# A change to a kernel

A Trainium2 kernel in raw Bass. Each change is traced through the code before it is run; then its result is given, and at the end why.

## The inputs

The reference program's inputs, by name, type and shape:

~~~text
x: float32 [8192, 128]
adj: int32 [8192, 8192]
L1_gnn_W: float32 [128, 128]
L1_gnn_a: float32 [256, 1]
L2_gnn_W: float32 [128, 128]
L2_gnn_a: float32 [256, 1]
L3_gnn_W: float32 [128, 128]
L3_gnn_a: float32 [256]
~~~

## The kernel

This version passes the check below. Parts that the changes do not touch are left out, as marked.

~~~python
from contextlib import ExitStack
import concourse.bass as bass
from concourse import mybir
F32 = mybir.dt.float32
BF16 = mybir.dt.bfloat16
FP8 = mybir.dt.float8e4
I32 = mybir.dt.int32
U32 = mybir.dt.uint32
U8 = mybir.dt.uint8
U16 = mybir.dt.uint16
ALU = mybir.AluOpType
ACT = mybir.ActivationFunctionType
AXX = mybir.AxisListType.X
# ... lines 14 to 16 left out
T = N // P
WORD = 16
WPG = P // WORD
COLS = 2 * WPG
# ... lines 21 to 36 left out
TC = CI // P
# ... lines 38 to 57 left out
S = N // W
# ... lines 59 to 73 left out
def hold(eng, sem, value):
    eng.wait_ge(sem, value)
    if not isinstance(value, int):
        eng.sem_inc(SPARE[0], 1)
# ... lines 78 to 93 left out
    def __init__(self, eng, sem, base=0):
        self.eng, self.sem, self.base, self.n = eng, sem, base, 0
    def did(self, ins):
        self.n += 1
        ins.then_inc(self.sem, 1)
    def settle(self):
        if self.base + self.n > 0:
            self.eng.wait_ge(self.sem, self.base + self.n)
    def do(self, ins):
        self.did(ins)
        self.settle()
class Count:
    def __init__(self, eng, sem, start=0):
        self.eng, self.sem, self.at, self.n = eng, sem, start, 0
    def wait(self, n=1):
# ... lines 109 to 111 left out
    def did(self, ins):
        self.n += 1
        ins.then_inc(self.sem, 1)
    def settle(self):
        n, self.n = self.n, 0
        self.wait(n)
    def do(self, ins):
        self.did(ins)
        self.settle()
class Tally:
    def __init__(self, eng, sem, start=0):
        self.eng, self.sem, self.n = eng, sem, 0
        self.reg = eng.alloc_register(f"tally_{sem.name}")
        eng.reg_mov(self.reg, start)
    def wait(self, n=1):
        self.eng.reg_add(self.reg, self.reg, n)
        hold(self.eng, self.sem, self.reg)
    def did(self, ins):
        self.n += 1
        ins.then_inc(self.sem, 1)
    def settle(self):
        n, self.n = self.n, 0
        self.wait(n)
    def do(self, ins):
        self.did(ins)
        self.settle()
def neighbour_max(nc, x, adj, mask_t, x_ext, nm, deg, consts, constants):
    ident_b, ident, powers, code_no, firsts, row_no, sel, found, due, stats = consts
    nohas = found
    with ExitStack() as ctx:
        sb = lambda n, s, d: ctx.enter_context(nc.sbuf_tensor(n, s, d))
        sem = SEMS[0]
        adjb = sb("adjb", [P, PIECES, PW], I32)
        stage = sb("stage", [P, 2, T, CI], FP8)
        lone = sb("lone", [P, 2, 2, CI], FP8)
        top = sb("top", [P, 2, CI], F32)
        merged = sb("merged", [P, CI], F32)
        ring = sb("ring", [P, SLOTS, F], F32)
        xs = sb("xs", [P, 3, T, F], BF16)
        codes = sb("codes", [P, NW], F32)
        opens = sb("opens", [P, T, WPG], F32)
        top_bit = sb("top_bit", [P, 1], F32)
        keys = sb("keys", [P, NW + (DEEP - 1) * MORE], F32)
        many = sb("many", [P, MORE], F32)
        many_no = sb("many_no", [P, MORE], I32)
        many_high = sb("many_high", [P, DEEP - 1, MORE], F32)
        srt = sb("srt", [P, SRT], F32)
        base = sb("base", [P, SRT], I32)
# ... lines 160 to 166 stand in the diff
        missed = sb("missed", [P, 1], F32)
        missed_all = sb("missed_all", [P, 1], F32)
        flag = sb("flag", [P, 1], I32)
        ones = sb("ones", [P, 1], BF16)
        tp = [ctx.enter_context(nc.psum_tensor(f"tp{i}", [P, TRB, P], BF16)) for i in range(2)]
        tally = ctx.enter_context(nc.psum_tensor("tally", [P, T, COLS], F32))
        first_ps = ctx.enter_context(nc.psum_tensor("first_ps", [P, 2, CI], F32))
        sums = ctx.enter_context(nc.psum_tensor("sums", [P, 2, CI], F32))
        cnt, code_ps, before = tally[:, :, COLS - 1], tally[:, :, 0:WPG], tally[:, :, WPG:COLS - 1]
        spare_sums = tally[:, :, :].rearrange("p t c -> p (t c)")[:, 0:2 * CI].rearrange("p (a n) -> p a n", a=2)
        sums_of = lambda n, lasts: spare_sums if lasts and n > TC * 2 and n % 2 else sums[:, :, :]
        turned_ps = tp[1][:, :, :].rearrange("p a b -> p (a b)").bitcast(F32)
        need_ps = tp[1][0:1, 0, 0:8].bitcast(F32)
        high = keys[:, 0:NW]
        low_half = adjb[:, :, :].bitcast(BF16).rearrange("p h (n two) -> p h n two", two=2)[:, :, :, 0]
        constants_on_pool, constants_on_vector, again = constants(merged)
        x_in = [sem(f"x_in{k}") for k in range(XQ)]
        sel_made = sem("sel_made")
        x_copied = sem("x_copied")
        x_back = sem("x_back")
        rows_step = sem("rows_step")
        x_added = sem("x_added")
        split = sem("split")
        low_ready = sem("low_ready")
        low_in = sem("low_in")
        adj_in = [sem(f"adj_in{h}") for h in range(PIECES)]
        transposed = sem("transposed")
        evacuated = sem("evacuated")
        stage_out = [sem("stage_out0"), sem("stage_out1")]
        counted = sem("counted")
# ... lines 197 to 202 stand in the diff
        need_summed = sem("need_summed")
        need_in = sem("need_in")
        sums_ready = sem("sums_ready")
        sums_used = sem("sums_used")
        top_turned = sem("top_turned")
        top_merged = sem("top_merged")
        top_used = sem("top_used")
        dve_step = sem("dve_step")
        side_step = sem("side_step")
        ring_step = sem("ring_step")
        idx_ready = sem("idx_ready")
        upper_free = sem("upper_free")
        lower_free = sem("lower_free")
        rest_free = sem("rest_free")
        gathered = sem("gathered")
        blanked = sem("blanked")
        rest_ready = sem("rest_ready")
        missed_ready = sem("missed_ready")
        missed_shared = sem("missed_shared")
        flag_ready = sem("flag_ready")
        fb_adj = sem("fb_adj")
        fb_adj_used = sem("fb_adj_used")
        fb_x = sem("fb_x")
        fb_step = sem("fb_step")
        nm_done = sem("nm_done")
        block = ctx.enter_context(nc.Block())
        lim = xs[:, :, :, :].rearrange("p k t f -> p (k t f)").bitcast(F32)[:, 0:N]
        FJ = 32
        xb = stage[:, 0, :, :].rearrange("p a b -> p (a b)").bitcast(F32)[:, 0:FJ * F]
        fb_rows = stage[:, 1, :, :].rearrange("p a b -> p (a b)").bitcast(I32)
        tmp = stage[:, 0, :, :].rearrange("p a b -> p (a b)").bitcast(F32)[:, FJ * F:2 * FJ * F]
        x_again = adjb[:, :, :].rearrange("p h n -> p (h n)").bitcast(F32).rearrange("p (t f) -> p t f", f=F)
# ... lines 235 to 237 left out
        def _(sp):
            for h in range(PIECES):
                sp.dma_start(adjb[:, h, :], adj[0:P, h * PW:(h + 1) * PW]).then_inc(adj_in[h], 16)
            def rows(t):
                for h in range(PIECES):
                    hold(sp, transposed, (t - 1) * 8 + (h + 1) * HT)
                    sp.dma_start(adjb[:, h, :], adj[bass.ds(t * P, P), h * PW:(h + 1) * PW]).then_inc(adj_in[h], 16)
# ... lines 245 to 255 left out
            with sp.If(more != 0):
                with sp.Fori(0, T) as t:
                    hold(sp, fb_adj_used, t + 1)
                    sp.dma_start(fb_rows, adj[bass.ds(t * P, P), :]).then_inc(fb_adj, 16)
                    with sp.Fori(0, N // FJ) as s:
                        hold(sp, fb_step, (t * (N // FJ) + s) * 3 + 1)
                        sp.dma_start(
                            xb, x[bass.ds(s * FJ, FJ), :].rearrange("j f -> (j f)").partition_broadcast(P),
                        ).then_inc(fb_x, 16)
        @block.gpsimd
        def _(pool):
# ... lines 267 to 287 left out
            def gather(k, first, number, done):
                for s in range(first, first + number):
                    pool.indirect_dma_start(ring[:, s, :], None, x_ext,
                                            bass.IndirectOffsetOnAxis(ap=idx[:, k, s:s + 1], axis=0)).then_inc(done, 16)
# ... lines 292 to 309 left out
                hold(pool, rest_free, t + 1)
                gather(k, FIRST[1], SIZES[1], low_in)
                pool.reg_add(extra.reg, extra.reg, 16 * SIZES[1])
                hold(pool, need_in, t + 1)
                for g in range(SURE, GROUPS):
                    rows = pool.value_load(need_i[0:1, k, g - SURE:g - SURE + 1], min_val=0, max_val=P)
                    with pool.If(rows != 0):
                        gather(k, FIRST[g], SIZES[g], low_in)
                        pool.reg_add(extra.reg, extra.reg, 16 * SIZES[g])
                    with pool.If(rows == 0):
                        nc.gpsimd.memset(ring[:, FIRST[g]:FIRST[g] + SIZES[g], :], -BIG).then_inc(blanked, 1)
                        pool.reg_add(blanks.reg, blanks.reg, 1)
            with pool.Fori(0, T // 2 - 1) as it:
                tile(it * 2, 0)
                tile(it * 2 + 1, 1)
            tile(T - 2, 0, False)
            tile(T - 1, 1, False)
            report()
            pool.wait_ge(x_back, 16)
            for quad in range(NC - 1):
                at = slice(quad * TC, (quad + 1) * TC)
                pool.wait_ge(rows_step, quad + 1)
                nc.gpsimd.tensor_tensor(out=nm[:, at, :], in0=nm[:, at, :], in1=x_again[:, at, :], op=ALU.add).then_inc(x_added, 1)
            pool.wait_ge(missed_ready, 1)
            nc.gpsimd.partition_all_reduce(missed_all[:, :], missed[:, :], P, bass.bass_isa.ReduceOp.max).then_inc(missed_shared, 1)
        @block.scalar
        def _(act):
            act.sem_inc(evacuated, 2)
            act.wait_ge(opens_free, 1)
            def lone_pair(p, b):
                hold(act, first_made, p + 1)
                nc.scalar.activation(lone[:, b, :, :], first_ps[:, :, :], ACT.Relu, saturate=False).then_inc(lone_made, 1)
# ... lines 342 to 349 stand in the diff
                                act.wait_ge(stage_out[q], quad * STORES * 16)
                        hold(act, transposed, t * 8 + e + 1)
                        nc.scalar.activation(stage[:, q, e * TRB:(e + 1) * TRB, k * P:(k + 1) * P],
                                             tp[e % 2][:, :, :].bitcast(U16), ACT.Sign, saturate=False).then_inc(evacuated, 1)
# ... lines 354 to 360 stand in the diff
            def store(quad, piece):
                if piece == 0:
                    act.wait_ge(evacuated, 2 + (quad + 1) * TC * 8)
                g = T // STORES
                rows = mask_t[quad, :, piece * g * CI:(piece + 1) * g * CI]
                act.dma_start(rows, stage[:, quad % 2, piece * g:(piece + 1) * g, :].rearrange("p a b -> p (a b)").bitcast(U8)).then_inc(stage_out[quad % 2], 16)
            for k in range(TC):
                phase(k, 0, k, needs=k >= 2, pairs=(-8, {8}) if k == TC - 1 else None, quad=0)
            for k in range(TC):
                phase(TC + k, 1, k, pairs=(8 * k, set(range(1, 9))), quad=0)
            for it in range(1, NC // 2):
                for q in range(2):
                    for k in range(TC):
                        phase((it * 2 + q) * TC + k, q, k, pairs=((it * 2 + q - 1) * 32 + 8 * k, set(range(1, 9))), quad=it)
            for k in range(TC):
                phase(T + k, 0, k, turn=False, needs=k < 2, pairs=((NC - 1) * 32 + 8 * k, set(range(1, 9 if k < TC - 1 else 8))))
            for q in range(2):
                act.wait_ge(stage_out[q], NC // 2 * STORES * 16)
            act.wait_ge(missed_shared, 1)
            nc.scalar.activation(flag[:, :], missed_all[:, :], ACT.Copy).then_inc(flag_ready, 1)
        @block.tensor
        def _(pe):
            pe.wait_ge(again, 5)
            def turn(t, e):
                if e % HT == 0:
                    hold(pe, adj_in[e // HT], (t + 1) * 16)
                pe.wait_ge(evacuated, t * 8 + e + 1)
                for i in range(TRB):
                    j = (e * TRB + i) * P
                    last = nc.tensor.transpose(tp[e % 2][:, i, :], low_half[:, j // PW, j % PW:j % PW + P], ident_b[:, :])
                last.then_inc(transposed, 1)
            def rows_in_need(s, k, turns):
                hold(pe, evacuated, (s + 2) * 8 + NEED_AT + 2 if turns else T * 8 + 2)
                hold(pe, need_made, s + 1)
                nc.tensor.matmul(need_ps, ones[:, :], need[:, k % 2, :], start=True, stop=True).then_inc(need_summed, 1)
            def count(q, k, e):
                for g in range(e * TRB, (e + 1) * TRB):
                    last = nc.tensor.matmul(tally[:, g, :], stage[:, q, g, k * P:(k + 1) * P], powers[:, :], start=True, stop=True)
                return last
            def firsts_of(p, q, n):
                hold(pe, lone_made, p)
                for a in range(2):
                    last = nc.tensor.matmul(first_ps[:, a, :], firsts[:, :], stage[:, q, 2 * n + a, :], start=True, stop=True)
                last.then_inc(first_made, 1)
            def sum_pair(p, b, n, lasts=False):
                hold(pe, lone_made, p + 1)
                if lasts and n == TC * 2 + 1:
                    pe.wait_ge(cnt_used, T + 1)
                hold(pe, sums_used, p if lasts and n > TC * 2 else p + 1)
                if p == 0:
                    pe.wait_ge(split, 5 * XQ)
                out = sums_of(n, lasts)
                for a in range(2):
                    for part_ in range(3):
                        last = nc.tensor.matmul(out[:, a, :], xs[:, part_, 2 * n + a, :], lone[:, b, a, :], start=(part_ == 0), stop=(part_ == 2))
                last.then_inc(sums_ready, 1)
            def turn_top(quad):
                hold(pe, top_merged, quad + 1)
                for k in range(TC):
                    last = nc.tensor.transpose(turned_ps[:, k * P:(k + 1) * P], merged[:, k * P:(k + 1) * P], ident[:, :])
# ... lines 421 to 431 stand in the diff
                            hold(pe, top_used, quad)
                        rows_in_need(t - 2, k, turns)
                    n = 8 * k + e
                    if quad is not None:
                        p = quad * 32 + n
                        if k == 0 and e == 0 and tops:
                            firsts_of(p + 1, 1 - q, n + 1)
                            sum_pair(p, n % 2, n)
                            hold(pe, evacuated, t * 8 + 2 if turns else T * 8 + 2)
                            turn_top(quad - 1)
                        else:
                            if n + 1 < 32:
                                firsts_of(p + 1, 1 - q, n + 1)
                            elif turns:
                                firsts_of(p + 1, q, 0)
                            sum_pair(p, n % 2, n, not turns)
                    elif k == TC - 1 and e == 7:
                        hold(pe, evacuated, t * 8 + 8 + 2)
# ... lines 450 to 455 stand in the diff
                        hold(pe, evacuated, t * 8 + COUNT_AT[e][-1] + 1 + 2)
                        for block_ in COUNT_AT[e]:
                            last = count(q, k, block_)
                        if e == 7:
                            last.then_inc(counted, 1)
            for k in range(TC):
                phase(k, 0, k, needs=k >= 2)
            for k in range(TC):
                phase(TC + k, 1, k, quad=0, tops=False)
            for it in range(1, NC // 2):
                for q in range(2):
                    for k in range(TC):
                        phase((it * 2 + q) * TC + k, q, k, quad=it * 2 + q - 1)
            for k in range(TC):
                phase(T + k, 0, k, turns=False, needs=k < 2, quad=NC - 1)
            turn_top(NC - 1)
        @block.vector
        def _(dve):
            constants_on_vector(dve)
            dve.sem_inc(sums_used, 1)
            dve.sem_inc(cnt_used, 1)
            steps = Steps(dve, dve_step)
            side = Steps(dve, side_step)
            tree = Steps(dve, ring_step)
            nc.vector.memset(top[:, 0, 0:F], -BIG).then_inc(low_ready, 1)
            steps.do(nc.vector.memset(ones[:, :], 1.0))
            steps.do(nc.vector.memset(opens[:, :, :], TOP_BIT))
            nc.vector.memset(top_bit[:, :], TOP_BIT).then_inc(opens_free, 1)
            steps.do(nc.vector.memset(need[:, :, :], 0.0))
            steps.do(nc.vector.memset(four[:, :], 4))
            steps.do(nc.vector.memset(exponents[:, :], EXPONENT))
            def split_quarter(i):
                at = slice(i * T // XQ, (i + 1) * T // XQ)
                dve.wait_ge(x_in[i], 16)
                for k in range(3):
                    nc.vector.tensor_copy(xs[:, k, at, :], nm[:, at, :]).then_inc(split, 1)
                    dve.wait_ge(split, 5 * i + 2 * k + 1)
                    if k < 2:
                        nc.vector.tensor_tensor(out=nm[:, at, :], in0=nm[:, at, :], in1=xs[:, k, at, :], op=ALU.subtract).then_inc(split, 1)
# ... lines 495 to 508 left out
            def into(s, first, second):
                tree.settle()
                one = lambda i: nm[:, bass.ds(s, 1), :] if i is None else ring[:, i:i + 1, :]
                return nc.vector.tensor_tensor(out=nm[:, bass.ds(s, 1), :], in0=one(first), in1=one(second), op=ALU.max)
            def merge(quad):
                hold(dve, sums_used, (quad + 1) * (T // 2) + 1)
                nc.vector.tensor_tensor(out=merged[:, :], in0=top[:, 0, :], in1=top[:, 1, :], op=ALU.max).then_inc(top_merged, 1)
            def take_top(quad):
                hold(dve, top_turned, quad + 1)
                tiles = nm[:, bass.ds(quad * TC, TC), :].rearrange("p k f -> p (k f)")
                nc.vector.tensor_tensor(out=tiles, in0=tiles, in1=turned_ps, op=ALU.max).then_inc(top_used, 1)
            rows_done = Steps(dve, rows_step)
            def lowest_of(quad):
                at = slice(quad * TC, (quad + 1) * TC)
                rows_done.did(nc.vector.tensor_reduce(lowest[:, at], nm[:, at, :], axis=AXX, op=ALU.min))
            def between(n):
                if n == LOWEST_AT:
                    dve.wait_ge(top_used, NC - 1)
                    dve.wait_ge(lower_free, T - TC + 1)
                    dve.wait_ge(rest_free, T - TC + 1)
                if LOWEST_AT <= n < LOWEST_AT + NC - 1:
                    lowest_of(n - LOWEST_AT)
            def row_statistics():
                rows_done.settle()
                dve.wait_ge(x_added, NC - 1)
                for t in range(T):
                    rows_done.did(nc.vector.bn_stats(bn[:, t, :], nm[:, t, :]))
                rows_done.settle()
                for t in range(T):
                    rows_done.did(nc.vector.bn_aggr(stats[:, t, :], bn[:, t, :]))
                rows_done.settle()
            def phase(t, k, extracts=True, finishes=True, quad=None, tops=True):
                s = t - 1
                old = t - 3
                h = HALF
                tops = tops and quad is not None and k == 0
                def bits(ap):
                    return ap.bitcast(I32)
                def step(e):
                    if quad is not None:
                        pair(quad * 32 + 8 * k + e, 8 * k + e, quad == NC - 1)
                    if quad == NC - 1:
                        between(8 * k + e)
                x, y = codes[:, :], many[:, :]
# ... lines 553 to 570 stand in the diff
                    hold(dve, upper_free, old + 2)
# ... lines 572 to 580 stand in the diff
                    side.settle()
                    nc.vector.tensor_tensor(out=by_group(x), in0=code_ps, in1=by_group(high), op=ALU.subtract).then_inc(cnt_used, 1)
                if finishes:
                    into(old, 0, 2).then_inc(lower_free, 1)
                if extracts:
                    hold(dve, cnt_used, s + 2)
                    steps.do(nc.vector.tensor_scalar(bits(high), bits(x), EXPONENT, None, ALU.bitwise_and))
                    steps.did(nc.vector.tensor_tensor(out=x, in0=x, in1=high, op=ALU.subtract))
                step(2)
                if extracts:
                    steps.settle()
                    steps.did(nc.vector.tensor_tensor(out=bits(x), in0=bits(x), in1=code_no[:, :], op=ALU.bitwise_or))
                    side.did(nc.vector.tensor_tensor(out=bits(high), in0=bits(high), in1=code_no[:, :], op=ALU.bitwise_or))
                    steps.settle()
                    steps.did(nc.vector.max(out=y, in_=x))
                step(3)
                if extracts:
                    steps.settle()
                    steps.did(nc.vector.tensor_scalar(many_no[:, :], bits(y), NW - 1, None, ALU.bitwise_and))
                if finishes:
                    hold(dve, rest_ready, old + 2)
                    tree.did(larger(h, h, h + h // 2, h // 2))
                if extracts:
                    steps.settle()
                    steps.did(nc.vector.tensor_tensor(out=bits(y), in0=bits(y), in1=many_no[:, :], op=ALU.bitwise_xor))
                if finishes:
                    tree.did(larger(h, h, h + h // 4, h // 4))
                for d in range(DEEP - 1):
                    if extracts:
                        steps.settle()
                        steps.did(nc.vector.tensor_tensor(out=bits(many_high[:, d, :]), in0=bits(y), in1=exponents[:, 0:1].to_broadcast([P, MORE]), op=ALU.bitwise_and))
                    if d == 0:
                        step(4)
# ... lines 614 to 617 left out
                    if extracts:
                        steps.settle()
                        if d + 1 < DEEP - 1:
                            steps.did(nc.vector.tensor_tensor(out=y, in0=y, in1=many_high[:, d, :], op=ALU.subtract))
# ... lines 622 to 625 left out
                if extracts:
                    later = keys[:, NW:NW + (DEEP - 1) * MORE].rearrange("p (d n) -> p d n", n=MORE)
                    steps.did(nc.vector.tensor_tensor(out=bits(later), in0=bits(many_high[:, :, :]), in1=many_no[:, :].unsqueeze(1).to_broadcast([P, DEEP - 1, MORE]), op=ALU.bitwise_or))
                    side.settle()
                    steps.settle()
                    steps.did(nc.vector.max(out=srt[:, 0:8], in_=keys[:, :]))
                step(5)
                for r in range(1, SRT // 8):
                    if extracts:
                        steps.settle()
                        steps.did(nc.vector.match_replace(out=keys[:, :], in_to_replace=srt[:, 8 * r - 8:8 * r], in_values=keys[:, :], imm_value=0.0))
                        steps.settle()
                        steps.did(nc.vector.max(out=srt[:, 8 * r:8 * r + 8], in_=keys[:, :]))
                    step(5 + r)
                if extracts:
                    steps.settle()
                    steps.did(nc.vector.scalar_tensor_tensor(out=base[:, :], in0=bits(srt[:, :]), scalar=NW - 1, in1=four[:, 0:1].to_broadcast([P, SRT]), op0=ALU.bitwise_and, op1=ALU.logical_shift_left))
                    side.did(nc.vector.scalar_tensor_tensor(out=pad[:, :], in0=srt[:, :], scalar=1.0, in1=row_no[:, 0:1].to_broadcast([P, SRT]), op0=ALU.is_lt, op1=ALU.mult))
                    nc.vector.tensor_scalar(need[:, (k + 1) % 2, 0:GROUPS - SURE], srt[:, FIRST[SURE]:FIRST[-1] + 1:SIZES[SURE]], 1.0, None, ALU.is_ge).then_inc(need_made, 1)
                    steps.settle()
                    steps.did(nc.vector.scalar_tensor_tensor(out=base[:, :], in0=bits(srt[:, :]), scalar=23, in1=base[:, :], op0=ALU.logical_shift_right, op1=ALU.bitwise_xor))
                    side.settle()
                    side.did(nc.vector.tensor_reduce(found[:, bass.ds(s, 1)], pad[:, 0:SLOTS], axis=AXX, op=ALU.add))
                    steps.settle()
                    nc.vector.tensor_tensor(out=idx[:, (k + 1) % 2, :], in0=pad[:, :], in1=base[:, :], op=ALU.max).then_inc(idx_ready, 1)
            for t in range(1, TC):
                phase(t, t, finishes=t >= 3)
                for i in SPLIT_BEHIND[t]:
                    split_quarter(i)
            dve.wait_ge(low_in, 16)
            for k in range(TC):
                phase(TC + k, k, quad=0, tops=False)
            for quad in range(2, NC):
                for k in range(TC):
                    phase(quad * TC + k, k, quad=quad - 1)
            for k in range(TC):
                phase(T + k, k, extracts=k < 1, finishes=k < 3, quad=NC - 1)
            merge(NC - 1)
            take_top(NC - 1)
# ... lines 665 to 670 stand in the diff
            rows_done.settle()
            dve.wait_ge(x_back, 16)
            last = slice(T - TC, T)
            rows_done.did(nc.vector.tensor_tensor(out=nm[:, last, :], in0=nm[:, last, :], in1=x_again[:, last, :], op=ALU.add))
            steps.do(nc.vector.scalar_tensor_tensor(out=lowest, in0=lowest, scalar=0.0, in1=deg[:, :], op0=ALU.is_le, op1=ALU.mult))
            steps.do(nc.vector.tensor_scalar(lowest, lowest, 1.0, None, ALU.min))
            steps.do(nc.vector.tensor_tensor(out=due[:, :], in0=due[:, :], in1=lowest, op=ALU.max))
            nc.vector.tensor_reduce(missed[:, :], due[:, :], axis=AXX, op=ALU.max).then_inc(missed_ready, 1)
            steps.do(nc.vector.tensor_scalar(nohas[:, :], deg[:, :], 0.0, None, ALU.is_equal))
            row_statistics()
            dve.wait_ge(flag_ready, 1)
            for q in range(2):
                dve.wait_ge(stage_out[q], NC // 2 * STORES * 16)
            more = dve.value_load(flag[0:1, 0:1], min_val=0, max_val=1)
            with dve.If(more != 0):
                dve.sem_inc(fb_adj_used, 1)
                dve.sem_inc(fb_step, 1)
                chunks = N // FJ
                with dve.Fori(0, T) as t:
                    hold(dve, fb_adj, (t + 1) * 16)
                    nc.vector.tensor_scalar(lim, fb_rows, 0.0, 2.0, ALU.not_equal, ALU.mult).then_inc(nm_done, 1)
                    hold(dve, nm_done, t * 3 + 1)
                    nc.vector.tensor_scalar(lim, lim, -1.0, BIG, ALU.add, ALU.mult).then_inc(nm_done, 1)
                    nc.vector.memset(ring[:, 0, :], -BIG).then_inc(nm_done, 1)
                    hold(dve, nm_done, t * 3 + 3)
                    with dve.Fori(0, chunks) as s:
                        n = (t * chunks + s) * 3 + 1
                        hold(dve, fb_x, (t * chunks + s + 1) * 16)
                        nc.vector.tensor_tensor(
                            out=tmp.rearrange("p (j f) -> p j f", f=F), in0=xb.rearrange("p (j f) -> p j f", f=F),
                            in1=lim[:, bass.ds(s * FJ, FJ)].unsqueeze(2).to_broadcast([P, FJ, F]), op=ALU.min).then_inc(fb_step, 1)
                        hold(dve, fb_step, n + 1)
                        nc.vector.tensor_reduce(ring[:, 1, :], tmp.rearrange("p (j f) -> p f j", f=F), axis=AXX, op=ALU.max).then_inc(fb_step, 1)
# ... lines 704 to 706 left out
                    nc.vector.tensor_copy(nm[:, bass.ds(t, 1), :].rearrange("p o f -> p (o f)"), ring[:, 0, :]).then_inc(fb_adj_used, 1)
                    hold(dve, fb_adj_used, t + 2)
                rows_done.did(nc.vector.tensor_scalar(lowest, nohas[:, :], -1.0, 1.0, ALU.mult, ALU.add))
# ... lines 710 to 712 left out
                rows_done.did(nc.vector.tensor_tensor(out=nm[:, :, :], in0=nm[:, :, :], in1=x_again, op=ALU.add))
                row_statistics()
def threshold_layer(nc, W1, a_src, a_dst, mask_t, xt_rows, X, stats, rstd, ident, sel):
    with ExitStack() as ctx:
        sb = lambda n, s, d: ctx.enter_context(nc.sbuf_tensor(f"{n}_1", s, d))
        sem = lambda n: SEMS[0](f"{n}_1")
# ... lines 719 to 745 left out
        with ExitStack() as pctx:
# ... lines 747 to 750 left out
            w_in, step, eps_made, rstd_made = sem("w_in"), sem("prep_step"), sem("eps_made"), sem("rstd_made")
# ... lines 752 to 770 left out
            def _(pool):
                pool.wait_ge(dm_sb, 1)
                nc.gpsimd.partition_all_reduce(D[:, :], dm[:, :], P, bass.bass_isa.ReduceOp.max).then_inc(d_all, 1)
# ... lines 774 to 811 left out
            def _(act):
                nc.scalar.preload_act_table_set(LN_EXP)
                act.wait_ge(eps_made, 1)
                nc.scalar.activation(rstd[:, :], stats[:, :, 1], ACT.Ln, bias=epsc[:, 0:1]).then_inc(rstd_made, 1)
                act.wait_ge(rstd_made, 1)
                nc.scalar.activation(rstd[:, :], rstd[:, :], ACT.Exp, scale=-0.5).then_inc(rstd_made, 1)
                for g in range(NG):
                    act.wait_ge(tr, g + 1)
                    nc.scalar.activation(XT[:, g * CI:(g + 1) * CI], banks[g % 4][:, :], ACT.Copy).then_inc(ev, 1)
# ... lines 821 to 826 left out
            def _(dve):
                s = Steps(dve, step)
                def normalise(g):
                    for t in range(g * NORM, (g + 1) * NORM):
                        last = nc.vector.tensor_scalar(X[:, t, :], X[:, t, :], stats[:, t, 0:1], rstd[:, t:t + 1], ALU.subtract, ALU.mult)
# ... lines 832 to 847 left out
                nc.vector.tensor_reduce(dm[:, :], sdh[:, :, 1], axis=AXX, op=ALU.max).then_inc(dm_sb, 1)
# ... lines 849 to 854 left out
                s.did(nc.vector.tensor_scalar(zcol[:, :], sdh[:, :, 0], D[:, 0:1], 0.0, ALU.add, ALU.max))
                s.settle()
                dve.sem_inc(nb_sb, 1)
                s.did(nc.vector.tensor_scalar(dd[:, :], sdh[:, :, 1], D[:, 0:1], None, ALU.subtract))
                s.did(nc.vector.tensor_scalar(ndd[:, :], sdh[:, :, 1], D[:, 0:1], -1.0, ALU.subtract, ALU.mult))
# ... lines 860 to 863 left out
                for src, to, first, times in ((B, kg, 0, SCALE), (G, km, 3, 1.0)):
                    s.do(nc.vector.tensor_scalar(rest[:, :], src[:, :], times, None, ALU.mult))
                    for k in range(3):
                        part = to[:, :, first + k]
                        s.do(nc.vector.tensor_copy(part, rest[:, :]))
                        if k < 2:
                            s.do(nc.vector.tensor_tensor(out=rest[:, :], in0=rest[:, :], in1=part, op=ALU.subtract))
# ... lines 871 to 928 left out
        def _(pool):
            for c in range(S):
# ... lines 931 to 937 left out
                nc.gpsimd.tensor_tensor(out=den[:, :], in0=den[:, :], in1=den3[:, :, 0], op=ALU.add).then_inc(den_made, 1)
# ... lines 939 to 941 left out
                nc.gpsimd.tensor_tensor(out=over[:, :], in0=logs[:, :], in1=zcol[:, col], op=ALU.add).then_inc(limit_step, 1)
# ... lines 943 to 945 left out
                nc.gpsimd.tensor_tensor(out=limit[:, :], in0=over[:, :], in1=logs[:, :], op=ALU.add).then_inc(limit_made, 1)
# ... lines 947 to 1030 left out
        def _(act):
            def take(c):
# ... lines 1033 to 1035 left out
                nc.scalar.activation(num[:, :, :], acc[:, :, :], ACT.Copy).then_inc(num_ready, 1)
            def rows_of(c):
# ... lines 1038 to 1040 left out
                nc.scalar.activation(qb[:, c % 2, :, :], row_ps[:, :, :], ACT.Copy).then_inc(z_made, 1)
            def signs(c, g):
# ... lines 1043 to 1047 left out
                for i in range(GT - (0 if c else 1 + g % 2)):
                    j = g * GT + i
                    nc.scalar.activation(above[:, n % AS, :, i, :], qb[:, c % 2, :, :], ACT.Sign, bias=nd[:, j:j + 1], scale=-1.0, saturate=False).then_inc(signs_made, 1)
            def keeps(c, g):
# ... lines 1052 to 1056 left out
                for i in range(GT - g % 2):
                    j = g * GT + i
                    nc.scalar.activation(u[:, n % US, :, i, :], ell[:, c % 2, :, :], ACT.Sign, bias=ndd[:, j:j + 1], saturate=False).then_inc(keeps_made, 1)
            def take_own(c):
# ... lines 1061 to 1063 left out
                nc.scalar.activation(hp[:, :, :].rearrange("p (h k) f -> p h (k f)", h=H), post_bank[:, :, :], ACT.Copy).then_inc(xw_made, 1)
# ... lines 1065 to 1067 left out
            def take_sums(c):
# ... lines 1069 to 1071 left out
                nc.scalar.activation(den7[:, :, :], den_ps[:, :, :], ACT.Copy).then_inc(den_sb, 1)
# ... lines 1073 to 1078 left out
            def logs_of(c):
# ... lines 1080 to 1083 left out
                nc.scalar.activation(den3[:, :, :].rearrange("p k n -> p (k n)"), row_ps[:, 0, 0:3 * KC], ACT.Copy).then_inc(den_taken, 1)
                act.wait_ge(den_made, 2 * c + 2)
                nc.scalar.activation(logs[:, :], den[:, :], ACT.Ln, bias=tiny[:, 0:1], scale=THR).then_inc(ln_done, 1)
            def limit_rows(c):
# ... lines 1088 to 1090 left out
                nc.scalar.activation(ell[:, c % 2, :, :], row_ps[:, :, :], ACT.Copy).then_inc(th_done, 1)
# ... lines 1092 to 1130 left out
        def _(dve):
# ... lines 1132 to 1135 left out
            def sign_here(g):
                if g >= AS:
                    dve.wait_ge(den_fed, g - AS + 1)
                for i in range(GT - 1 - g % 2, GT):
                    j = g * GT + i
                    nc.vector.tensor_scalar(above[:, g % AS, :, i, :], qb[:, 0, :, :], nd[:, j:j + 1], 1.0, ALU.is_le, ALU.subtract, saturate=False).then_inc(own_signs, 1)
# ... lines 1142 to 1149 left out
            def keep_here(c, g):
# ... lines 1151 to 1153 left out
                nc.vector.tensor_scalar(u[:, n % US, :, GT - 1, :], ell[:, c % 2, :, :], dd[:, j:j + 1], 1.0, ALU.is_gt, ALU.subtract, saturate=False).then_inc(own_keeps, 1)
# ... lines 1155 to 1175 left out
            def post(c):
                dve.wait_ge(post_ps, c + 1)
                dve.wait_ge(ratio_made, c + 1)
                for k in range(KC):
                    nc.vector.scalar_tensor_tensor(out=hp[:, k, :], in0=post_bank[:, k // TC, k % TC * F:(k % TC + 1) * F], scalar=ratio[:, c % 2, k:k + 1],
                                                   in1=hp[:, k, :], op0=ALU.mult, op1=ALU.add).then_inc(post_used, 1)
# ... lines 1182 to 1185 left out
            def rest(c, k):
                xc = X[:, c * KC:(c + 1) * KC, :]
                if k == 0:
                    dve.wait_ge(ex_done, c + 1)
                    steps.did(nc.vector.scalar_tensor_tensor(out=hp[:, :, :], in0=hp[:, :, :], scalar=0.0, in1=ex[:, :, :], op0=ALU.max, op1=ALU.add))
                elif k == 1:
                    steps.settle()
                    nc.vector.scalar_tensor_tensor(out=xc, in0=hp[:, :, :], scalar=-1.0, in1=xc, op0=ALU.add, op1=ALU.add).then_inc(rest_done, 1)
# ... lines 1194 to 1197 left out
                else:
                    steps.settle()
                    for i in range(KC):
                        steps.did(nc.vector.bn_aggr(stats[:, c * KC + i, :], bn[:, i, :]))
# ... lines 1202 to 1245 left out
def attention_layer(nc, layer, W, a_src, a_dst, mask_t, X, nohas, stats, rstd, ident, lastrow, row_scores, out=None):
    fresh = layer == 2
    with ExitStack() as ctx:
        sb = lambda n, s, d: ctx.enter_context(nc.sbuf_tensor(f"{n}_{layer}", s, d))
        def sem(n):
            return SEMS[0](f"{n}_{layer}")
# ... lines 1252 to 1272 left out
        def load_mask(sp, c, b, k):
            src = mask_t[bass.ds(c, 1), :, :].rearrange("c p (t n) -> p (c t) n", n=CI)
            sp.dma_start(m[:, b, k * QJ:(k + 1) * QJ, :].bitcast(U8), src[:, k * QJ:(k + 1) * QJ, :]).then_inc(mask_in[b][k], 16)
        with ExitStack() as pctx:
# ... lines 1277 to 1279 left out
            w_in, step, eps_made, rstd_made = psem("w_in"), psem("prep_step"), psem("eps_made"), psem("rstd_made")
# ... lines 1281 to 1301 left out
            def _(pool):
                pool.wait_ge(dm_sb, 1)
                nc.gpsimd.partition_all_reduce(D[:, :], dm[:, :], P, bass.bass_isa.ReduceOp.max).then_inc(d_all, 1)
# ... lines 1305 to 1348 left out
            def _(act):
                nc.scalar.preload_act_table_set(LN_EXP)
                if fresh:
                    act.wait_ge(eps_made, 1)
                    nc.scalar.activation(rstd[:, :], stats[:, :, 1], ACT.Ln, bias=epsc[:, 0:1]).then_inc(rstd_made, 1)
                    act.wait_ge(rstd_made, 1)
                    nc.scalar.activation(rstd[:, :], rstd[:, :], ACT.Exp, scale=-0.5).then_inc(rstd_made, 1)
                for g in range(NG):
                    act.wait_ge(tr, g + 1)
                    nc.scalar.activation(XT[:, g * CI:(g + 1) * CI], banks[g % 4][:, :], ACT.Copy).then_inc(ev, 1)
# ... lines 1359 to 1362 left out
                nc.scalar.activation(turned_scores[:, :], banks[7][0:T, 0:P], ACT.Copy).then_inc(sd_rows, 1)
            @block.vector
            def _(dve):
                s = Steps(dve, step)
                def normalise(g):
                    for t in range(g * NORM, (g + 1) * NORM):
                        last = nc.vector.tensor_scalar(X[:, t, :], X[:, t, :], stats[:, t, 0:1], rstd[:, t:t + 1], ALU.subtract, ALU.mult)
                    last.then_inc(x_ready, 1)
                s.do(nc.vector.tensor_tensor(out=cm[:, :], in0=ident[:, :], in1=lastrow[:, :], op=ALU.subtract))
# ... lines 1372 to 1390 left out
                s.do(nc.vector.tensor_reduce(zc[:, :], XT[:, :], axis=AXX, op=ALU.add))
# ... lines 1392 to 1396 left out
                nc.vector.tensor_reduce(dm[:, :], sdh[:, :, 1], axis=AXX, op=ALU.max).then_inc(dm_sb, 1)
# ... lines 1398 to 1437 left out
        def _(sp):
            def store(c):
                hold(sp, x_normed, (c + 1) * TC)
                col = bass.ds(c * TC, TC)
                sp.dma_start(out.rearrange("(t p) f -> p t f", p=P)[:, col, :], X[:, col, :]).then_inc(out_written, 16)
            def load_rows(c, b):
                sp.dma_start(z[:, b, :], row_scores[bass.ds(c * CI, CI)].partition_broadcast(P)).then_inc(z_in[b], 16)
            load_rows(1, 1)
            with sp.Fori(0, NC // 2 - 1) as it:
                for b in range(2):
# ... lines 1448 to 1452 left out
                    if out is not None:
                        store(it * 2 + b)
            if out is not None:
# ... lines 1456 to 1459 left out
        def _(pool):
            def for_lone(c, b):
                nc.gpsimd.tensor_tensor(out=lone_part[:, b, :, :], in0=mean_w[:, :].unsqueeze(1).to_broadcast([P, TC, F]),
                                        in1=nohas[:, bass.ds(c * TC, TC)].unsqueeze(2).to_broadcast([P, TC, F]), op=ALU.mult).then_inc(lone_made, 1)
# ... lines 1464 to 1470 left out
        def _(pe):
            def row_terms(c):
                nc.tensor.matmul(row_bank[:, :], Urep[:, :], XT[:, bass.ds(c * CI, CI)], start=True, stop=True).then_inc(z_ps, 1)
# ... lines 1474 to 1495 left out
        def _(act):
            def take(c, b):
                hold(act, w_used, WR + (c + 1) * T)
                hold(act, num_used, c + 1)
                nc.scalar.activation(num[:, :], acc[b][:, :], ACT.Copy).then_inc(num_ready, 1)
# ... lines 1501 to 1529 left out
        def _(dve):
# ... lines 1531 to 1536 left out
            def post(c, b):
# ... lines 1538 to 1541 left out
                for k in range(2):
                    s.did(nc.vector.tensor_tensor(out=rd[:, 2 * k:2 * k + 2], in0=hb[k][:, :].rearrange("p (a n) -> p a n", a=2)[:, :, F],
                                                  in1=nohas[:, bass.ds(c * TC + 2 * k, 2)], op=ALU.add))
# ... lines 1545 to 1547 left out
                for k in range(TC):
                    s.did(nc.vector.scalar_tensor_tensor(out=hp[:, k, :], in0=raw[k][:, 0:F], scalar=rd[:, k:k + 1],
                                                         in1=lone_part[:, b, k, :], op0=ALU.mult, op1=ALU.add))
# ... lines 1551 to 1553 left out
            def post_rest(c, b):
# ... lines 1555 to 1558 left out
                s.do(nc.vector.scalar_tensor_tensor(out=hp[:, :, :], in0=hp[:, :, :], scalar=0.0, in1=ex, op0=ALU.max, op1=ALU.add))
                xc = X[:, bass.ds(c * TC, TC), :]
                s.do(nc.vector.scalar_tensor_tensor(out=xc, in0=hp[:, :, :], scalar=-1.0, in1=xc, op0=ALU.add, op1=ALU.add))
                for k in range(TC):
                    last = nc.vector.bn_stats(bn[:, k, :], X[:, bass.ds(c * TC + k, 1), :].rearrange("p o f -> p (o f)"))
# ... lines 1564 to 1566 left out
            def standardise(c):
                hold(dve, rs_made, c * 2 + 2)
                hold(dve, mv_made, (c + 1) * TC)
                for k in range(TC):
                    xk = X[:, bass.ds(c * TC + k, 1), :].rearrange("p o f -> p (o f)")
                    nc.vector.tensor_scalar(xk, xk, mv[:, k, 0:1], rs[:, k:k + 1], ALU.subtract, ALU.mult).then_inc(x_normed, 1)
# ... lines 1573 to 1602 left out
def program(nc, x, adj, W1, a1, W2, a2, W3, a3, out):
# ... lines 1604 to 1607 left out
    with ExitStack() as ctx:
        SPARE[:] = [ctx.enter_context(nc.semaphore("spare"))]
        sb = lambda n, s, d: ctx.enter_context(nc.sbuf_tensor(n, s, d))
        X = sb("X", [P, T, F], F32)
        ident = sb("ident", [P, P], F32)
        lastrow = sb("lastrow", [P, P], F32)
        deg = sb("deg", [P, T], F32)
        nohas = sb("nohas", [P, T], F32)
        stats = sb("stats", [P, T, 2], F32)
        rstd = sb("rstd", [P, T], F32)
        sel = sb("sel", [P, 3, 1], F32)
        with Phase(nc), ExitStack() as c0:
# ... lines 1620 to 1668 left out
            neighbour_max(nc, x, adj, mask_t, x_ext, X, deg, (ident_b, ident, powers, code_no, firsts, row_no, sel, nohas, rstd, stats), constants)
        with Phase(nc):
            threshold_layer(nc, W1, a1[0:F, :], a1[F:2 * F, :], mask_t, xt_rows, X, stats, rstd, ident, sel)
        with Phase(nc):
            attention_layer(nc, 2, W2, a2[0:F, :], a2[F:2 * F, :], mask_t, X, nohas, stats, rstd, ident, lastrow, row_scores[0, :])
        with Phase(nc):
            attention_layer(nc, 3, W3, a3[F:2 * F, :], a3[0:F, :], mask_t, X, nohas, stats, rstd, ident, lastrow, row_scores[1, :], out)
# ... lines 1676 to 1692 left out
~~~

## The check

Each version is built for the chip and then run in the instruction-level simulator with its race detector on. The run must end, and the outputs must be finite and agree with the reference within bounds. A version can fail by a data race, a semaphore race, a deadlock, NaN or inf, wrong values, a read of memory that it has not written, or a refusal by the build. The simulator fills memory that was never written with NaN and refuses most reads of bytes that still belong to an earlier tile.

## Change 1, to the kernel above

~~~diff
--- before.py
+++ after.py
@@ -160,7 +160,6 @@
         four = sb("four", [P, 1], I32)
         exponents = sb("exponents", [P, 1], I32)
         pad = sb("pad", [P, SRT], F32)
-        junk = stats[:, :, 0]
         idx = sb("idx", [P, 2, SRT], U32)
         need = sb("need", [P, 2, 4], BF16)
         need_i = sb("need_i", [1, 2, 4], I32)
@@ -197,6 +196,7 @@
         opens_made = sem("opens_made")
         opens_free = sem("opens_free")
         cnt_used = sem("cnt_used")
+        degrees_made = sem("degrees_made")
         first_made = sem("first_made")
         lone_made = sem("lone_made")
         need_made = sem("need_made")
@@ -342,8 +342,15 @@
             def phase(t, q, k, turn=True, needs=True, pairs=None, quad=None):
                 if 1 <= t <= T:
                     act.wait_ge(counted, t)
+                    if t > 1:
+                        act.wait_ge(degrees_made, 2 * t - 2)
+                    nc.scalar.activation(stats[:, :, 0], cnt, ACT.Copy, accum_out=deg[:, t - 1:t]).then_inc(degrees_made, 1)
+                    nc.scalar.activation(stats[:, :, 1], cnt, ACT.Sign, accum_out=due[:, t - 1:t], saturate=False).then_inc(degrees_made, 1)
                     nc.scalar.activation(opens[:, :, 1:WPG], before, ACT.Relu, bias=top_bit[:, 0:1], scale=-TOP_BIT).then_inc(opens_made, 1)
                 for e in range(8):
+                    lone_first = turn and k == 0 and e == 1 and t >= 2 * TC
+                    if lone_first:
+                        lone_pair(pairs[0] + e + 1, (e + 1) % 2)
                     if turn:
                         if k == 0 and e == 0:
                             if quad > 0:
@@ -354,7 +361,7 @@
                     if e == NEED_AT and needs:
                         hold(act, need_summed, t - 1)
                         nc.scalar.activation(need_i[0:1, k % 2, :], need_ps, ACT.Copy).then_inc(need_in, 1)
-                    if pairs is not None and e + 1 in pairs[1]:
+                    if pairs is not None and e + 1 in pairs[1] and not lone_first:
                         lone_pair(pairs[0] + e + 1, (e + 1) % 2)
                     if e in STORE_AT and t >= TC:
                         store(t // TC - 1, k * len(STORE_AT) + STORE_AT.index(e))
@@ -421,11 +428,10 @@
                 last.then_inc(top_turned, 1)
             def phase(t, q, k, turns=True, needs=True, quad=None, tops=True):
                 for e in range(8):
-                    if turns:
+                    behind_top = e == 1 and k == 0 and quad is not None and tops
+                    if turns and not behind_top:
                         if e == NEED_AT + 1 and needs:
                             hold(pe, need_in, t - 1)
-                        if e == 1 and k == 0 and quad is not None and tops:
-                            hold(pe, top_used, quad)
                         turn(t, e)
                     if e == NEED_AT and needs:
                         if not turns and k == 0:
@@ -450,6 +456,9 @@
                         for a in range(2):
                             last = nc.tensor.matmul(first_ps[:, a, :], firsts[:, :], stage[:, q, a, :], start=True, stop=True)
                         last.then_inc(first_made, 1)
+                    if turns and behind_top:
+                        hold(pe, top_used, quad)
+                        turn(t, e)
                     if turns and e >= 2:
                         if e == 2:
                             hold(pe, cnt_used, t + 1)
@@ -553,18 +562,17 @@
                 by_group = lambda ap: ap.rearrange("p (g w) -> p g w", w=WPG)
                 if tops:
                     merge(quad - 1)
+                    hold(dve, top_merged, quad)
+                    step(0)
                 if finishes:
                     hold(dve, gathered, (old + 1) * 16 * SIZES[0])
                     larger(0, 0, h // 2, h // 2).then_inc(upper_free, 1)
+                if not tops:
+                    step(0)
                 if extracts:
                     hold(dve, counted, s + 1)
                     hold(dve, opens_made, s + 1)
                     steps.did(nc.vector.tensor_tensor(out=bits(by_group(high)), in0=bits(code_ps), in1=bits(opens[:, :, :]), op=ALU.bitwise_and))
-                    side.did(nc.vector.tensor_scalar(junk, cnt, -1.0, 0.0, ALU.add, ALU.max))
-                    side.did(nc.vector.tensor_reduce(deg[:, bass.ds(s, 1)], cnt, axis=AXX, op=ALU.add))
-                if tops:
-                    hold(dve, top_merged, quad)
-                step(0)
                 if tops:
                     take_top(quad - 1)
                 if finishes:
@@ -572,9 +580,6 @@
                     tree.did(larger(0, 0, h // 4, h // 4))
                 if finishes:
                     tree.did(larger(0, 0, 1, 1))
-                if extracts:
-                    side.settle()
-                    side.did(nc.vector.tensor_reduce(due[:, bass.ds(s, 1)], junk, axis=AXX, op=ALU.add))
                 step(1)
                 if extracts:
                     steps.settle()
@@ -665,6 +670,8 @@
             dve.wait_ge(top_used, NC)
             steps.settle()
             side.settle()
+            dve.wait_ge(degrees_made, 2 * T)
+            steps.do(nc.vector.tensor_tensor(out=due[:, :], in0=deg[:, :], in1=due[:, :], op=ALU.subtract))
             steps.do(nc.vector.tensor_scalar(due[:, :], due[:, :], -1.0, float(SLOTS), ALU.mult, ALU.add))
             steps.did(nc.vector.scalar_tensor_tensor(out=due[:, :], in0=due[:, :], scalar=row_no[:, 0:1], in1=found[:, :], op0=ALU.mult, op1=ALU.not_equal))
             lowest_of(NC - 1)
~~~

### Trace

1. Hunks in order.
 - `junk`, a view of `stats[:, :, 0]`, goes away.
 - Semaphore `degrees_made` is new.
 - ACT phase, 1 <= t <= T: a wait and two activations reading PSUM `cnt` (bank or banks of `tally`), writing `stats[:, :, 0]`, `stats[:, :, 1]` and by `accum_out` one column of `deg` and of `due`.
 - ACT at k == 0, e == 1, t >= 2*TC with `turn`: `lone_pair` moves ahead of the evacuation; the old place is skipped.
 - PE at e == 1, k == 0 with `tops`: `turn(t, 1)` and its `top_used` hold move behind `firsts_of`/`sum_pair`.
 - DVE phase: `step(0)` moves, and the three degree ops and one `side.settle()` leave.
 - DVE tail: a wait for `degrees_made` at 2*T and `due = deg - due`.

2. Sizes. Pair numbers use 32 per quad with two row blocks each, so T = 64; `tp[1]` as F32 holds TC*P columns. With 8 blocks per phase TRB = 8, giving a 2 KiB `tp`, TC = 4, CI = 512, NC = 16. `tally` is 64*16*4 = 4 KiB, two banks. PSUM: 1+1+2+2+2 = 8 banks, unchanged.

3. Is the arithmetic the same? Before, `due` summed max(cnt - 1, 0). Now `deg` sums cnt, `due` first sums Sign(cnt), and the tail forms the difference. For whole counts c >= 0, c - sign(c) is 0 at 0, 0 at 1 and c - 1 above. Equal, exactly, in fp32. The later `tensor_scalar(due, -1.0, SLOTS)` gets the same number. The builder of `powers` is left out, but `deg` was already the sum of `cnt`, so the column is a count.

4. Do the values of `degrees_made` fit? t = 1: no wait, count goes to 2. t = 2: waits 2, goes to 4. t = 33: waits 64. t = T = 64: waits 126, ends at 128. Phases t = 65..67 add none. The tail waits 128. Only ACT increments it, so no other increment can meet the wait. The self-wait settles each rewrite of both junk columns before the next pair; `deg` and `due` columns differ per t.

5. Are the new operands legal? ACT reads fp32 PSUM and writes fp32 SBUF; output and input are both [P, T], accumulators [P, 1] fp32. The Trainium skill's ScalarE page lists an accumulator output of an ACTIVATE, and puts cheap functions in every set. How the builder resets the accumulator between two activations is not shown. Nothing printed asks for a zeroed `deg`, and each column is written by one instruction.

6. Who else holds `tally`? ACT starts after `counted` t. DVE reads `code_ps` only after `opens_made` s+1 = t, attached to the Relu that follows the two new activations on ACT. The page on PSUM calls ScalarE's queue strict FIFO, so the Relu's completion stands behind the two reads. DVE's subtraction then gives `cnt_used`, and PE's next `count` holds `cnt_used` t+1: initial 1 plus t subtractions. The spare sums in `tally` wait `cnt_used` T+1 at n = 9 of the last quad, which also stands behind t = T. The removed DVE reads of `cnt` took no separate release with them.

7. Other uses of `stats`, `deg`, `due`. `stats` is next written by `bn_aggr` in `row_statistics`, after the 2*T wait. `deg` is first read in the tail, after it too. The subtraction writes in place over in1 element by element and uses `steps.do`, so the following `due` op sees it. Columns 0 and 1 of `stats` are interleaved but share no bytes.

8. Does PE skip `need_in` in the moved turn? The hold sits under `e == NEED_AT + 1`, now inside the branch skipped for e == 1. It matters if NEED_AT = 0, whose line is not printed. In the untouched last quad, `hold(pe, top_used, quad)` runs at e == NEED_AT, k == 0; with NEED_AT = 0 that would stand before `turn_top(quad - 1)` of the same e, which the hold needs, and the passing code would hang. NEED_AT is therefore not 0, and the lost hold is empty.

9. First top phase, t = 8, quad = 1, p = 32. PE: `turn(8, 0)`, `firsts_of(33)`, `sum_pair(32)`, hold evacuated 66, `turn_top(0)`. Then e = 1: `firsts_of(34)` holds lone_made 34, meaning `lone_pair(33)`, which ACT does at e = 0 (pairs[0] + 1 = 33). `sum_pair(33)` holds lone_made 34 and `sums_used` 34, which needs DVE pair 32, then `top_used` 1 and `turn(8, 1)`.
 DVE: `merge(0)` needs `sums_used` 33, from pairs 0..31 plus 1; then top_merged 1; `step(0)` takes pair 32 on `sums_ready` 33, already issued by PE. Then gathered, counted 8, opens_made 8, `take_top(0)`, giving top_used 1. None of these waits for PE's e = 1.
 `step(1)`, pair 33, is after `take_top`, and `sum_pair(33)` does not wait for it.

10. ACT at t = 8, e = 1: `lone_pair(34)` holds first_made 35, given by PE's `firsts_of(34)`, which now precedes `turn(8, 1)`. Then evacuation waits transposed 66. With the PE turn moved but ACT not, a cycle would have been: ACT waiting transposed 66 before lone_pair(34); PE needs only lone_pair(33), so even that was free. `lone[:, 0]` was read by `sum_pair(32)`, earlier on PE than `firsts_of(34)`; TensorE completes matmuls in program order, so first_made 35 covers the read. No pair is lost or doubled: 2 is in `set(range(1, 9))` and the old site is guarded.

11. Middle and last. t = 32 repeats with quad = 7, same offsets. t = T has `turn=False`, so `lone_first` is false, and PE issues neither turn, matching ACT. t = 4, quad 0, has `tops=False` on PE and t < 8 on ACT: both keep the old order.

12. `turned_ps` is `tp[1]`: block 7 of t-1 is evacuated by the hold on t*8+2, and `turn(t, 1)` overwrites it only after `top_used`. No bank meeting between PE and DVE.

13. DVE reorder. `step(0)` writes `top` after `top_merged`, which closes the WAR with `merge`. `between(0)` at t = T still precedes `take_top`, as it did. The removed `side.settle()` guarded `junk` only; `side.settle()` before the subtraction and before `max` stay, and `Steps` counts its own increments, so no value is left over.

14. Weighing: no fault found. The riskiest new access is ACT's read of `cnt` against PE's next `count`, closed by the Relu's `opens_made` and then `cnt_used`. What remains is the accumulator's handling in the builder and unseen uses of `deg`. The forecast is a pass.

Verdict before the run: it passes the check (chance of passing: 84 in 100).

### Result

The version passed the check. It also gave the right result on a Trainium2 chip.

## Why change 1 passed

A near version failed with a data race:

~~~text
PsumBankConflict: PSUM bank conflict (core 0): DVE READ(tally) and the earlier Activation READ(tally) both use PSUM bank 2, partitions 0-31, and nothing orders them: the earlier instruction is Activation instruction #10 and engine DVE is only synchronized with Activation instructions through #9.
Prior Instruction I-1069 : ACT Activation out=[dt.float32@stats_set:[[128, 128], [2, 64]], dt.float32@deg_set:[[64, 128], [1, 1]]] in=[dt.float32@tally_set+15:[[1024, 128], [16, 64]], 0, 1, 0] func=ActivationFunctionType.Copy  update:S[degrees_made]++1
[cut]
~~~

From that version to this one:

~~~diff
--- before.py
+++ after.py
@@ -161,5 +161,4 @@
         exponents = sb("exponents", [P, 1], I32)
         pad = sb("pad", [P, SRT], F32)
-        junk = stats[:, :, 0]
         idx = sb("idx", [P, 2, SRT], U32)
         need = sb("need", [P, 2, 4], BF16)
@@ -344,10 +343,9 @@
                 if 1 <= t <= T:
                     act.wait_ge(counted, t)
-                    nc.scalar.activation(opens[:, :, 1:WPG], before, ACT.Relu, bias=top_bit[:, 0:1], scale=-TOP_BIT).then_inc(opens_made, 1)
                     if t > 1:
                         act.wait_ge(degrees_made, 2 * t - 2)
-                    nc.scalar.activation(junk, cnt, ACT.Copy, accum_out=deg[:, t - 1:t]).then_inc(degrees_made, 1)
-                    act.wait_ge(degrees_made, 2 * t - 1)
-                    nc.scalar.activation(junk, cnt, ACT.Sign, accum_out=due[:, t - 1:t], saturate=False).then_inc(degrees_made, 1)
+                    nc.scalar.activation(stats[:, :, 0], cnt, ACT.Copy, accum_out=deg[:, t - 1:t]).then_inc(degrees_made, 1)
+                    nc.scalar.activation(stats[:, :, 1], cnt, ACT.Sign, accum_out=due[:, t - 1:t], saturate=False).then_inc(degrees_made, 1)
+                    nc.scalar.activation(opens[:, :, 1:WPG], before, ACT.Relu, bias=top_bit[:, 0:1], scale=-TOP_BIT).then_inc(opens_made, 1)
                 for e in range(8):
                     lone_first = turn and k == 0 and e == 1 and t >= 2 * TC
@@ -416,5 +414,4 @@
                 if lasts and n == TC * 2 + 1:
                     pe.wait_ge(cnt_used, T + 1)
-                    pe.wait_ge(degrees_made, 2 * T)
                 hold(pe, sums_used, p if lasts and n > TC * 2 else p + 1)
                 if p == 0:
@@ -466,6 +463,4 @@
                         if e == 2:
                             hold(pe, cnt_used, t + 1)
-                            if t > 0:
-                                pe.wait_ge(degrees_made, 2 * t)
                         hold(pe, evacuated, t * 8 + COUNT_AT[e][-1] + 1 + 2)
                         for block_ in COUNT_AT[e]:
~~~

The weak place is `tally`. The Activation engine now reads `cnt` there while Vector reads `code_ps` from the same banks. The columns differ, but the Trainium skill's PSUM page says two engines in one bank and quadrant collide even as two reads at disjoint columns.

What holds is the order of three Activation instructions. The Copy and the Sign come first, and the Relu carrying `.then_inc(opens_made, 1)` comes last. Vector's `hold(dve, opens_made, s + 1)` therefore waits behind both `cnt` reads.

The near version put the Relu first. Its message shows Vector synchronized only through Activation #9 while #10, the Copy incrementing `degrees_made`, may still be reading bank 2. #9 is likely that Relu, and the unnamed Vector read likely one of `code_ps`. No line there made Vector wait for `degrees_made` before that read; the waits for it sat on TensorE (two), on Activation itself, and on Vector only in the tail.

With the Relu last, those two TensorE waits can go: `opens_made` leads to Vector's subtraction, whose `cnt_used` gates the next `count` at t + 1 and the spare sums at T + 1.

The deciding rule, order between engines per bank, stands in both message and skill page. The version also gave the right result on the chip.

The trace in hindsight. Step 6 decided it: it put the Copy and Sign ahead of the Relu, tied Vector's read to `opens_made`, and carried the chain on to `cnt_used`. The near version's conflict is exactly the loss of that order.

Recounted: `tally` is 64 × 16 × 4 = 4096 bytes, two banks; the self-wait is 64 at t = 33 and 126 at t = 64; at t = 8 the evacuation count is 66 and `transposed` 66.

Steps 9 and 13 rest on `pair`, whose body is left out, and step 13 also on the unprinted `LOWEST_AT`. Step 5's open doubt about the accumulator between two activations did not show in the result.

To carry over. When an engine gains reads of a PSUM bank that another engine also reads, check that the increment the other engine waits on covers the last new read, even where the columns are disjoint: one on that read itself or on a compute instruction issued after it on the same engine does, one on a bare nop does not.
